# A change to a kernel

A Trainium2 kernel in Tile for eight cores. Each change is traced through the code before it is run; then its result is given, and at the end why.

## The inputs

From the reference program:

~~~python
kernel_name = 'mk_perceiver_d1_seqx_r4_b7184f'
~~~

The reference program's inputs, by name, type and shape, before any split over the cores:

~~~text
x: bfloat16 [1, 256, 256]
ctx_768: bfloat16 [1, 4096, 192]
L0_xattn_Wq: bfloat16 [256, 1024]
L0_xattn_Wk: bfloat16 [192, 1024]
L0_xattn_Wv: bfloat16 [192, 1024]
L0_xattn_Wo: bfloat16 [1024, 256]
L0_xattn_bo: bfloat16 [256]
L0_attn_w_attn: bfloat16 [256, 288]
L0_attn_w_proj: bfloat16 [256, 256]
L0_ffn_router_w: bfloat16 [256, 8]
L0_ffn_router_b: bfloat16 [8]
L0_ffn_routed_w1: bfloat16 [8, 256, 128]
L0_ffn_routed_w3: bfloat16 [8, 256, 128]
L0_ffn_routed_w2: bfloat16 [8, 128, 256]
L0_ffn_shared_w1: bfloat16 [2, 256, 128]
L0_ffn_shared_w3: bfloat16 [2, 256, 128]
L0_ffn_shared_w2: bfloat16 [2, 128, 256]
~~~

## The kernel

This version passes the check below.

~~~python
import concourse.bass as bass
from concourse import mybir
BF = mybir.dt.bfloat16
F32 = mybir.dt.float32
I32 = mybir.dt.int32
ACTF = mybir.ActivationFunctionType
ALU = mybir.AluOpType
AX = mybir.AxisListType
E = mybir.EngineType
NCORES = 8
T = 256
TOK = T // NCORES
EPS = 1e-5
NEG = -1e30
L_LO, L_HI = 1e-20, 1e20
def input_shard_spec():
    heads = (None, ("core_a", "core_b", "hbm"))
    return {"L0_xattn_Wq": heads, "L0_xattn_Wk": heads, "L0_xattn_Wv": heads}
def kernel(tc, ins, outs):
    nc = tc.nc
    x, ctx, out = ins["x"], ins["ctx_768"], outs[0]
    Wq, Wk, Wv = ins["L0_xattn_Wq"], ins["L0_xattn_Wk"], ins["L0_xattn_Wv"]
    Wo, bo = ins["L0_xattn_Wo"], ins["L0_xattn_bo"]
    Wa, Wp = ins["L0_attn_w_attn"], ins["L0_attn_w_proj"]
    RW, RB = ins["L0_ffn_router_w"], ins["L0_ffn_router_b"]
    groups = [list(range(NCORES))]
    with tc.manual_schedule(engines={E.PE, E.DVE, E.Activation, E.Pool, E.SP}), tc.sbuf_pool(name="const", bufs=1) as cp:
        def sb(shape, dt, name):
            return cp.tile(shape, dt, name=name)
        zz = sb([128, 512], BF, "zz")
        nc.vector.memset(zz[:], 0.0)
        xT = sb([128, 2, 256], BF, "xT")
        xt = sb([128, 2, 256], BF, "xt")
        nc.scalar.dma_start(out=xt[:], in_=x[0].rearrange("(t p) c -> p t c", p=128))
        nc.scalar.preload_act_table_set("natural_log_exp_and_others")
        ctxT = sb([128, 5, 2048], BF, "ctxT")
        pairs = ctx[0].rearrange("(n two) c -> n (two c)", two=2)
        def load_ctx(windows, lo, hi):
            c = 64 * windows.start
            nc.sync.dma_start_transpose(ctxT[:, windows, lo:hi], pairs[lo:hi, c:c + 128 * len(range(windows.start, windows.stop, 2))])
        even, odd = slice(0, 5, 2), slice(1, 4, 2)
        load_ctx(even, 0, 256)
        load_ctx(odd, 0, 512)
        load_ctx(even, 256, 512)
        for lo in (512, 1024, 1536):
            load_ctx(even, lo, lo + 512)
            load_ctx(odd, lo, lo + 512)
        nc.sync.dma_start_transpose(xT[:], x[0])
        def pieces(eng, w, name):
            t = sb([128, 3, 128], BF, name)
            for h in range(2):
                eng.dma_start(out=t[64 * h:64 * h + 64], in_=w[:, :].rearrange("(j p) n -> p j n", p=64))
            return t
        wk3 = pieces(nc.gpsimd, Wk, "wk3")
        wq = sb([128, 2, 128], BF, "wq")
        nc.gpsimd.dma_start(out=wq[:], in_=Wq.rearrange("(c p) n -> p c n", p=128))
        wv3 = pieces(nc.scalar, Wv, "wv3")
        ident = sb([128, 128], BF, "ident")
        nc.gpsimd.memset(ident[:], 0.0)
        nc.gpsimd.affine_select(out=ident[:], in_=ident[:], pattern=[[-1, 128]], base=0, channel_multiplier=1,
                                compare_op=ALU.not_equal, fill=1.0)
        ones = sb([128, 128], BF, "ones")
        nc.vector.memset(ones[:], 1.0 / 256)
        coff = sb([128, 128], BF, "coff")
        nc.vector.memset(coff[:], -1.0 / 256)
        cdiag = sb([128, 128], BF, "cdiag")
        nc.vector.tensor_tensor(out=cdiag[:], in0=ident[:], in1=ones[:], op=ALU.subtract)
        epsc = sb([128, 1], F32, "epsc")
        nc.vector.memset(epsc[:], EPS)
        vaug = sb([128, 8, 2, 2, 2, 65], BF, "vaug")
        nc.vector.memset(vaug[:].rearrange("p u e t h d -> p (u e t h) d")[:, :, 64:65], 1.0)
        v2aug = sb([128, 2, 17], BF, "v2aug")
        nc.vector.memset(v2aug[:], 1.0)
        halfi = sb([TOK, TOK], BF, "halfi")
        nc.vector.tensor_scalar(out=halfi[:], in0=ident[0:TOK, 0:TOK], scalar1=0.5, scalar2=None, op0=ALU.mult)
        one1 = sb([128, 128], BF, "one1")
        nc.vector.memset(one1[:], 1.0)
        maskf = sb([128, 2, 256], BF, "maskf")
        nc.gpsimd.memset(maskf[:], 0.0)
        nc.gpsimd.affine_select(out=maskf[:], in_=maskf[:], pattern=[[-128, 2], [1, 256]], base=0, channel_multiplier=-1,
                                compare_op=ALU.is_ge, fill=NEG)
        hm = sb([128, 8, TOK], BF, "hm")
        nc.gpsimd.memset(hm[:], 1.0)
        nc.gpsimd.affine_select(out=hm[:], in_=hm[:], pattern=[[-16, 8], [0, TOK]], base=0, channel_multiplier=1,
                                compare_op=ALU.is_ge, fill=0.0)
        nc.gpsimd.affine_select(out=hm[:], in_=hm[:], pattern=[[16, 8], [0, TOK]], base=15, channel_multiplier=-1,
                                compare_op=ALU.is_ge, fill=0.0)
        cmove = sb([128, 2, 2, 128], BF, "cmove")
        nc.gpsimd.memset(cmove[:], -1.0 / 256)
        for c in range(2):
            for m in range(2):
                nc.gpsimd.affine_select(out=cmove[:, c, m], in_=cmove[:, c, m], pattern=[[-2, 128]], base=128 * c - m,
                                        channel_multiplier=1, compare_op=ALU.not_equal, fill=1.0 - 1.0 / 256)
        bob = sb([128, 2], BF, "bob")
        nc.sync.dma_start(out=bob[:], in_=bo.rearrange("(p m) -> p m", m=2))
        bor = sb([1, 256], BF, "bor")
        nc.sync.dma_start(out=bor[:], in_=bo.rearrange("(o n) -> o n", o=1))
        wo = sb([128, 8, 256], BF, "wo")
        nc.sync.dma_start(out=wo[:], in_=Wo.rearrange("(r p) n -> p r n", p=128))
        wa = sb([128, 2, 288], BF, "wa")
        nc.sync.dma_start(out=wa[:], in_=Wa.rearrange("(p c) n -> p c n", c=2))
        wp = sb([64, 4, 256], BF, "wp")
        for g in range(4):
            nc.sync.dma_start(out=wp[g * 16:(g + 1) * 16, :, :], in_=Wp[g * 64:(g + 1) * 64, :].rearrange("(h d) n -> d h n", d=16))
        rwb = sb([128, 2, 8], BF, "rwb")
        nc.sync.dma_start(out=rwb[:], in_=RW.rearrange("(p c) e -> p c e", c=2))
        rbb = sb([TOK, 8], BF, "rbb")
        nc.sync.dma_start(out=rbb[:], in_=RB.rearrange("(o e) -> o e", o=1).to_broadcast([TOK, 8]))
        w1 = sb([128, 10, 2, 128], BF, "w1")
        w3 = sb([128, 10, 2, 128], BF, "w3")
        w2 = sb([128, 10, 256], BF, "w2")
        for wt, n in ((w1, "w1"), (w3, "w3")):
            for lo, hi, kind in ((0, 8, "routed"), (8, 10, "shared")):
                nc.sync.dma_start(out=wt[:, lo:hi].rearrange("p e c h -> p e (c h)"),
                                  in_=ins["L0_ffn_%s_%s" % (kind, n)].rearrange("e (p c) h -> p e (c h)", c=2))
        nc.sync.dma_start(out=w2[:, 0:8, :], in_=ins["L0_ffn_routed_w2"].rearrange("e p n -> p e n"))
        nc.sync.dma_start(out=w2[:, 8:10, :], in_=ins["L0_ffn_shared_w2"].rearrange("e p n -> p e n"))
        kT = sb([128, 2, 2048], BF, "kT")
        qT = sb([128, 256], BF, "qT")
        oT = sb([128, 256], BF, "oT")
        oall = sb([128, 8, TOK], BF, "oall")
        x1b = sb([128, 2, TOK], BF, "x1b")
        xall = sb([128, 2, 8, TOK], BF, "xall")
        ob = sb([TOK, 256], BF, "ob")
        oball = sb([TOK, 8, 256], BF, "oball")
        okc = sb([TOK, 2], BF, "okc")
        okall = sb([TOK, 8, 2], BF, "okall")
        okm = sb([1, 1], F32, "okm")
        redo = sb([1, 1], I32, "redo")
        masko = sb([128, 2, TOK], BF, "masko")
        xo = sb([128, 2, TOK], BF, "xo")
        wom = sb([128, 8], BF, "wom")
        wpm = sb([64, 4], BF, "wpm")
        wkr = sb([128, 2, 8, 16], BF, "wkr")
        rwf = sb([128, 2, 8], F32, "rwf")
        rbf = sb([TOK, 8], F32, "rbf")
        def prepare():
            pid = nc.gpsimd.partition_id()
            nc.gpsimd.tensor_copy(masko[:], maskf[:, :, bass.ds(pid * TOK, TOK)])
            nc.gpsimd.tensor_copy(xo[:], xT[:, :, bass.ds(pid * TOK, TOK)])
            t = sb([128, 8, 128], F32, "rowsum")
            nc.gpsimd.tensor_tensor(out=t[:], in0=wo[:, :, 0:128], in1=wo[:, :, 128:256], op=ALU.add)
            n = 64
            while n:
                nc.gpsimd.tensor_tensor(out=t[:, :, 0:n], in0=t[:, :, 0:n], in1=t[:, :, n:2 * n], op=ALU.add)
                n //= 2
            nc.gpsimd.tensor_scalar(out=wom[:], in0=t[:, :, 0], scalar1=-1.0 / 256, scalar2=None, op0=ALU.mult)
            nc.gpsimd.tensor_scalar(out=wkr[:], in0=wa[:, :, 256:272].unsqueeze(2).to_broadcast([128, 2, 8, 16]), scalar1=0.25,
                                    scalar2=None, op0=ALU.mult)
            nc.gpsimd.tensor_copy(rwf[:], rwb[:])
            nc.gpsimd.tensor_copy(rbf[:], rbb[:])
            wps = sb([64, 4], F32, "wps")
            nc.vector.tensor_reduce(out=wps[:], in_=wp[:], axis=AX.X, op=ALU.add)
            nc.vector.tensor_scalar(out=wpm[:], in0=wps[:], scalar1=-1.0 / 256, scalar2=None, op0=ALU.mult)
        BANK = 2048
        def bank(pool, shape, b, name, dt=F32):
            return pool.tile(shape, dt, name=name, offset=b * BANK)
        def rsqrt(dst, src):
            nc.scalar.activation(dst, src, ACTF.Ln, bias=epsc[:])
            nc.scalar.activation(dst, dst, ACTF.Exp, scale=-0.5)
        def normalise(avs, onorm, name):
            rl = sb([128, 2, 2], F32, "rl" + name)
            nc.vector.reciprocal(rl[:], avs[:, :, :, 64])
            nc.vector.tensor_tensor(out=onorm[:].rearrange("p q h d -> p h q d"), in0=avs[:, :, :, 0:64],
                                    in1=rl[:].unsqueeze(3).to_broadcast([128, 2, 2, 64]), op=ALU.mult)
        on = sb([128, 2, 2, 64], BF, "on")
        avs = sb([128, 2, 2, 65], F32, "avs")
        def transpose_out(pool, b):
            otp = bank(pool, [128, 256], b, "otp%d" % b, BF)
            for qt in range(2):
                nc.tensor.transpose(otp[:, qt * 128:(qt + 1) * 128], on[:, qt].rearrange("p a d -> p (a d)"), ident[:])
            nc.vector.tensor_copy(oT[:], otp[:])
        def count_bad(dst, l, shape, name):
            ge = sb(shape, F32, name + "g")
            nc.vector.tensor_scalar(out=ge[:], in0=l, scalar1=L_LO, scalar2=None, op0=ALU.is_ge)
            le = sb(shape, F32, name + "e")
            nc.vector.tensor_scalar(out=le[:], in0=l, scalar1=L_HI, scalar2=None, op0=ALU.is_le)
            nc.vector.tensor_tensor(out=ge[:], in0=ge[:], in1=le[:], op=ALU.mult)
            nc.vector.tensor_reduce(out=dst, in_=ge[:], axis=AX.X, op=ALU.min)
        ok = sb([128, 2], BF, "ok")
        def cross_fast(pa):
            with tc.sbuf_pool(name="wrk", bufs=10) as wk:
                def pair(n):
                    return [bank(pa, [128, 512], 2 + i, "%s%d" % (n, i)) for i in range(2)]
                st0, st1 = pair("st")
                spare = bank(pa, [128, 512], 1, "spare")
                def warm(n, t=spare):
                    for _ in range(n):
                        nc.tensor.matmul(t[:], zz[:, 0:128], zz[:], start=True, stop=True)
                warm(8)
                st6 = sb([128, 2, 6], F32, "st6")
                mv = sb([128, 2, 2], F32, "mv")
                for t in range(2):
                    nc.vector.bn_stats(out=st6[:, t], in_=xt[:, t])
                for t in range(2):
                    nc.vector.bn_aggr(out=mv[:, t], in_=st6[:, t])
                rstd = sb([128, 2], F32, "rstd")
                rsqrt(rstd[:], mv[:, :, 1])
                xn = sb([128, 2, 256], BF, "xn")
                xnT = sb([128, 2, 256], BF, "xnT")
                xps = [bank(pa, [128, 256], 4 + 2 * c, "xps%d" % c, BF) for c in range(2)]
                for t in range(2):
                    nc.vector.tensor_scalar(out=xn[:, t], in0=xt[:, t], scalar1=mv[:, t, 0:1], scalar2=rstd[:, t:t + 1],
                                            op0=ALU.subtract, op1=ALU.mult)
                    for c in range(2):
                        nc.tensor.transpose(xps[c][:, t * 128:(t + 1) * 128], xn[:, t, c * 128:(c + 1) * 128], ident[:])
                nc.vector.tensor_copy(xnT[:, 0], xps[0][:])
                nc.scalar.copy(xnT[:, 1], xps[1][:])
                kv_ps = {}
                def project(u, ps):
                    project_k(u, ps)
                    project_v(u, ps)
                def project_k(u, ps):
                    kv_ps[u] = ps
                    for j in range(3):
                        for eo in range(2):
                            r = slice(64 * eo, 64 * eo + 64)
                            nc.tensor.matmul(ps[eo][:, 0:256], wk3[r, j, :], ctxT[r, 2 * eo + j, u * 256:(u + 1) * 256],
                                             start=(j == 0), stop=False, skip_group_check=True)
                def project_v(u, ps):
                    for t in range(2):
                        for j in range(3):
                            for eo in range(2):
                                r = slice(64 * eo, 64 * eo + 64)
                                n = u * 256 + 128 * t
                                nc.tensor.matmul(ps[eo][:, 256 + 128 * t:384 + 128 * t], ctxT[r, 2 * eo + j, n:n + 128], wv3[r, j, :],
                                                 start=False, stop=(j == 2 and t == 1), skip_group_check=True)
                def kvp(u):
                    t = bank(pa, [128, 2, 512], 0, "kvp%d" % u)
                    return [t[:, 0], t[:, 1], t]
                def evac_k(u):
                    n = slice(u * 256, (u + 1) * 256)
                    if len(kv_ps[u]) == 3:
                        nc.vector.tensor_copy(kT[:, :, n], kv_ps[u][2][:, :, 0:256])
                    else:
                        for eo in range(2):
                            nc.vector.tensor_copy(kT[:, eo, n], kv_ps[u][eo][:, 0:256])
                def evac_v(u):
                    dst = vaug[:, u].rearrange("p e t h d -> p e (t h) d")[:, :, :, 0:64]
                    if len(kv_ps[u]) == 3:
                        nc.vector.tensor_copy(dst, kv_ps[u][2][:, :, 256:512].rearrange("p e (b d) -> p e b d", d=64))
                    else:
                        for eo in range(2):
                            nc.vector.tensor_copy(dst[:, eo], kv_ps[u][eo][:, 256:512].rearrange("p (b d) -> p b d", d=64))
                sc, P = {}, {}
                def scores(k):
                    sc[k] = bank(pa, [128, 2, 2, 256], 4 + 2 * (k % 2), "sc%d" % k)
                    for eo in range(2):
                        for h in range(2):
                            r = slice(64 * h, 64 * h + 64)
                            nc.tensor.matmul(sc[k][:, h, eo], kT[r, eo, k * 128:(k + 1) * 128], qT[r, :], start=True, stop=True, skip_group_check=True)
                    P[k] = wk.tile([128, 2, 2, 256], BF, name="P")
                    nc.scalar.activation(P[k][:], sc[k][:], ACTF.Exp, scale=0.125)
                def attend(k):
                    for eo in range(2):
                        for h in range(2):
                            for qt in range(2):
                                for rt in range(2 if k < 14 else 1):
                                    r = slice(64 * rt, 64 * rt + 64) if k < 14 else slice(0, 128)
                                    first = k == 0 and eo == 0 and h == 0 and qt == 0
                                    last = k == (15 if rt == 0 else 13) and eo == 1 and h == 1 and qt == 1
                                    nc.tensor.matmul(avv[rt][:, h, qt], P[k][r, h, eo, qt * 128:(qt + 1) * 128], vaug[r, k // 2, eo, k % 2, h, :],
                                                     start=first, stop=last, skip_group_check=True)
                kv0 = kvp(0)
                project_k(0, kv0)
                for c in range(2):
                    nc.tensor.matmul(st1[:, 0:256], wq[:, c, :], xnT[:, c, :], start=(c == 0), stop=(c == 1))
                nc.scalar.copy(qT[:], st1[:, 0:256])
                for t in range(2):
                    nc.vector.tensor_copy(kT[:, :, t * 128:(t + 1) * 128], kv_ps[0][2][:, :, t * 128:(t + 1) * 128])
                scores(0)
                scores(1)
                project_v(0, kv0)
                project(1, pair("kvq"))
                evac_k(1)
                evac_v(0)
                scores(2)
                project(2, kvp(2))
                evac_v(1)
                evac_k(2)
                evac_v(2)
                scores(3)
                project(3, pair("kvr"))
                evac_k(3)
                evac_v(3)
                avv = [t[:, 0:260].rearrange("p (h q d) -> p h q d", h=2, q=2) for t in pair("av")]
                def proj(u):
                    project(u, kvp(u))
                    evac_k(u)
                    evac_v(u)
                steps = {"s": scores, "p": proj, "a": attend}
                order = "s4 s5 p4 s6 a0 a1 s7 a2 a3 p5 s8 a4 s9 a5 s10 p6 s11 a6 a7 s12 a8 p7 s13 a9 a10 s14 a11 s15 a12 a13 a14 a15"
                for o in order.split():
                    steps[o[0]](int(o[1:]))
                prepare()
                av1 = sb([128, 2, 2, 65], F32, "av1")
                nc.vector.tensor_copy(av1[:], avv[1])
                nc.vector.tensor_tensor(out=avs[:], in0=avv[0], in1=av1[:], op=ALU.add)
                normalise(avs, on, "f")
                state = pre(pa, "f")
                warm(1, bank(pa, [128, 512], 1, "spare2"))
                transpose_out(pa, 3)
                return state
        def cross_exact(xa):
            with tc.sbuf_pool(name="xw", bufs=2) as xw:
                dg = sb([128, 2, 2, 128], BF, "dgx")
                for h in range(2):
                    r = slice(64 * h, 64 * h + 64)
                    for qt in range(2):
                        mp = sb([128, 8], F32, "mp%d%d" % (h, qt))
                        for i in range(8):
                            s = bank(xa, [128, 512], i % 2, "xs%d%d%d" % (h, qt, i))
                            nc.tensor.matmul(s[:], qT[r, qt * 128:(qt + 1) * 128], kT[r, i // 4, (i % 4) * 512:(i % 4) * 512 + 512],
                                             start=True, stop=True)
                            nc.vector.tensor_reduce(out=mp[:, i:i + 1], in_=s[:], axis=AX.X, op=ALU.max)
                        nm = sb([128, 1], F32, "nm%d%d" % (h, qt))
                        nc.vector.tensor_reduce(out=nm[:], in_=mp[:], axis=AX.X, op=ALU.max)
                        nc.vector.tensor_scalar(out=dg[:, h, qt], in0=ident[:], scalar1=nm[:], scalar2=-1.0, op0=ALU.mult, op1=ALU.mult)
                avx = bank(xa, [128, 512], 2, "avx")
                avv = avx[:, 0:260].rearrange("p (h q d) -> p h q d", h=2, q=2)
                for k in range(16):
                    sc = bank(xa, [128, 2, 2, 256], 4, "xsc%d" % k)
                    for h in range(2):
                        r = slice(64 * h, 64 * h + 64)
                        for eo in range(2):
                            nc.tensor.matmul(sc[:, h, eo], one1[:], dg[:, h].rearrange("p q n -> p (q n)"),
                                             start=(eo == 0), stop=False, skip_group_check=True)
                        for eo in range(2):
                            nc.tensor.matmul(sc[:, h, eo], kT[r, eo, k * 128:(k + 1) * 128], qT[r, :], start=False, stop=True, skip_group_check=True)
                    P = xw.tile([128, 2, 2, 256], BF, name="xP")
                    nc.scalar.activation(P[:], sc[:], ACTF.Exp, scale=0.125)
                    for eo in range(2):
                        for h in range(2):
                            for qt in range(2):
                                i = (eo * 2 + h) * 2 + qt
                                nc.tensor.matmul(avv[:, h, qt], P[:, h, eo, qt * 128:(qt + 1) * 128], vaug[:, k // 2, eo, k % 2, h, :],
                                                 start=(k == 0 and i == 0), stop=(k == 15 and i == 7), skip_group_check=True)
                nc.vector.tensor_copy(avs[:], avv)
                normalise(avs, on, "x")
                transpose_out(xa, 0)
                return pre(xa, "x")
        def pre(pb, nm_):
            s2 = [bank(pb, [128, 512], 4 + kc, "s2%d%s" % (kc, nm_)) for kc in range(2)]
            X = bank(pb, [128, 2, TOK], 6, "X" + nm_)
            O = bank(pb, [TOK, 256], 7, "O" + nm_)
            for kc in range(2):
                nc.tensor.matmul(s2[kc][:], ident[:], masko[:, kc:kc + 1, :].to_broadcast([128, 16, TOK]), start=True, stop=False, skip_group_check=True)
            for m in range(2):
                for c in range(2):
                    nc.tensor.matmul(X[:, m], cmove[:, c, m], xo[:, c, :], start=(m == 0 and c == 0), stop=False, skip_group_check=True)
                    nc.tensor.matmul(X[:, m], (cdiag if c == m else coff)[:], bob[:, c:c + 1].to_broadcast([128, TOK]),
                                     start=False, stop=False, skip_group_check=True)
            for c in range(2):
                nc.tensor.matmul(O[:, c * 128:(c + 1) * 128], xo[:, c, :], ident[:], start=(c == 0), stop=False, skip_group_check=True)
            nc.tensor.matmul(O[:], one1[0:1, 0:TOK], bor[:], start=False, stop=False, skip_group_check=True)
            return s2, X, O
        def rest(cc, pb, exact, state):
            nm_ = "x" if exact else "f"
            s2, X, O = state
            def st(shape, dt, name):
                return sb(shape, dt, name + nm_)
            banks = {"a": 3, "b": 2, "c": 0, "d": 1}
            used = []
            def ps(shape, tag, dt=F32):
                used.append(tag)
                return bank(pb, shape, banks[tag], "t%d%s" % (len(used), nm_), dt)
            def warm(n, tag):
                D = ps([128, 512], tag)
                for _ in range(n):
                    nc.tensor.matmul(D[:], zz[:, 0:128], zz[:], start=True, stop=True)
            def residual(lo, hi):
                for r in range(lo, hi):
                    nc.tensor.matmul(O[:], oall[:, r, :], wo[:, r, :], start=False, stop=False, skip_group_check=True)
            if True:
                cc.remote_dma_broadcast_einops(oall[:], oT[:].rearrange("p (s c) -> p s c", s=8), remote_sem=cc.sems[0],
                                               rearrange="R p S c -> S p R c")
                warm(4, "d")
                if not exact:
                    count_bad(ok[:, 0:1], avs[:, :, :, 64].rearrange("p h q -> p (h q)"), [128, 4], "cb")
                cc.wait_inc(cc.sems[0], 16, acquire=[oall[:]])
                for r in range(8):
                    nc.tensor.matmul(X[:], wom[:, r:r + 1].to_broadcast([128, 128]), oall[:, r:r + 1, :].to_broadcast([128, 2, TOK]),
                                     start=False, stop=False, skip_group_check=True)
                    for m in range(2):
                        nc.tensor.matmul(X[:, m], wo[:, r, m:256:2], oall[:, r, :], start=False, stop=(r == 7), skip_group_check=True)
                nc.vector.tensor_copy(x1b[:], X[:])
                cc.remote_dma_broadcast_einops(xall[:], x1b[:], remote_sem=cc.sems[1], repeat="R p b c -> S p b R c")
                warm(1, "d")
                sq1 = st([128, 2, TOK], BF, "sq1")
                nc.vector.tensor_tensor(out=sq1[:], in0=x1b[:], in1=x1b[:], op=ALU.mult)
                qp = ps([128, 2, TOK], "a")
                for m in range(2):
                    for c in range(2):
                        nc.tensor.matmul(qp[:, m], wa[:, c, m * 128:(m + 1) * 128], x1b[:, c, :], start=(m == 0 and c == 0), stop=(c == 1), skip_group_check=True)
                v1 = ps([128, TOK], "b")
                for c in range(2):
                    nc.tensor.matmul(v1[:], ones[:], sq1[:, c, :], start=(c == 0), stop=(c == 1))
                rs1 = st([128, TOK], F32, "rs1")
                rsqrt(rs1[:], v1[:])
                warm(2, "d")
                qs = st([128, 2, TOK], BF, "qs")
                nc.vector.tensor_tensor(out=qs[:], in0=qp[:], in1=rs1[:].unsqueeze(1).to_broadcast([128, 2, TOK]), op=ALU.mult)
                qb2 = st([128, 2, 8, TOK], BF, "qb2")
                for m in range(2):
                    nc.vector.tensor_tensor(out=qb2[:, m], in0=hm[:], in1=qs[:, m:m + 1, :].to_broadcast([128, 8, TOK]), op=ALU.mult)
                cc.wait_inc(cc.sems[1], 16, acquire=[xall[:]])
                xa_ = [xall[:, c].rearrange("p r n -> p (r n)") for c in range(2)]
                kp = ps([128, 256], "c")
                for c in range(2):
                    nc.tensor.matmul(kp[:], wkr[:, c].rearrange("p r d -> p (r d)"), xa_[c], start=(c == 0), stop=(c == 1))
                sqa = st([128, 2, 256], BF, "sqa")
                nc.scalar.activation(sqa[:], xall[:].rearrange("p c r n -> p c (r n)"), ACTF.Square)
                vp = ps([128, 2, 16], "d")
                for kc in range(2):
                    for c in range(2):
                        nc.tensor.matmul(vp[:, kc], xa_[c][:, kc * 128:(kc + 1) * 128], wa[:, c, 272:288], start=(kc == 0 and c == 0), stop=(c == 1), skip_group_check=True)
                kT2 = st([128, 256], BF, "kT2")
                rsk = st([128, 2], F32, "rsk")
                vk = ps([128, 2], "b")
                for kc in range(2):
                    for c in range(2):
                        nc.tensor.matmul(vk[:, kc:kc + 1], sqa[:, c, kc * 128:(kc + 1) * 128], ones[:, 0:1], start=(kc == 0 and c == 0), stop=(c == 1), skip_group_check=True)
                if exact:
                    vr = ps([128, 256], "a")
                    for c in range(2):
                        nc.tensor.matmul(vr[:], ones[:], sqa[:, c, :], start=(c == 0), stop=(c == 1))
                    rsr = st([128, 256], F32, "rsr")
                    rsqrt(rsr[:], vr[:])
                    nc.vector.tensor_tensor(out=kT2[:], in0=kp[:], in1=rsr[:], op=ALU.mult)
                    dg2 = st([128, 4, 128], BF, "dg2")
                    mask4 = st([128, 2, 4, TOK], BF, "mask4")
                    nc.vector.tensor_copy(mask4[:], masko[:].unsqueeze(2).to_broadcast([128, 2, 4, TOK]))
                    for g in range(4):
                        sn = ps([128, 256], "c")
                        nc.tensor.matmul(sn[:], qb2[:, g // 2, (g % 2) * 4:(g % 2) * 4 + 4].rearrange("p h q -> p (h q)"), kT2[:], start=True, stop=False, skip_group_check=True)
                        for kc in range(2):
                            nc.tensor.matmul(sn[:, kc * 128:(kc + 1) * 128], mask4[:, kc].rearrange("p h q -> p (h q)"), ident[:], start=False, stop=True, skip_group_check=True)
                        n2 = st([128, 1], F32, "n2%d" % g)
                        nc.vector.tensor_reduce(out=n2[:], in_=sn[:], axis=AX.X, op=ALU.max)
                        nc.vector.tensor_scalar(out=dg2[:, g], in0=ident[:], scalar1=n2[:], scalar2=-1.0, op0=ALU.mult, op1=ALU.mult)
                    for kc in range(2):
                        nc.tensor.matmul(s2[kc][:], one1[:], dg2[:].rearrange("p g n -> p (g n)"), start=False, stop=False, skip_group_check=True)
                else:
                    nc.vector.tensor_copy(kT2[:], kp[:])
                rsqrt(rsk[:], vk[:])
                P2 = st([128, 2, 512], BF, "P2")
                for kc in range(2):
                    for m in range(2):
                        nc.tensor.matmul(s2[kc][:, m * 256:(m + 1) * 256], kT2[:, kc * 128:(kc + 1) * 128],
                                         qb2[:, m].rearrange("p h q -> p (h q)"), start=False, stop=(m == 1), skip_group_check=True)
                    nc.scalar.activation(P2[:, kc], s2[kc][:], ACTF.Exp, scale=1.0 if exact else rsk[:, kc:kc + 1])
                residual(0, 4)
                nc.vector.tensor_tensor(out=v2aug[:, :, 0:16], in0=vp[:], in1=rsk[:].unsqueeze(2).to_broadcast([128, 2, 16]), op=ALU.mult)
                av2 = ps([128, 4, 17], "a")
                for kc in range(2):
                    for g in range(4):
                        nc.tensor.matmul(av2[:, g], P2[:, kc, g * 128:(g + 1) * 128], v2aug[:, kc, :], start=(kc == 0 and g == 0),
                                         stop=(kc == 1 and g == 3), skip_group_check=True)
                residual(4, 8)
                rl2 = st([128, 4], F32, "rl2")
                nc.vector.reciprocal(rl2[:], av2[:, :, 16])
                if not exact:
                    check_l2 = lambda: count_bad(ok[:, 1:2], av2[:, :, 16], [128, 4], "sb")
                yn = st([128, 4, 16], BF, "yn")
                nc.vector.tensor_tensor(out=yn[:], in0=av2[:, :, 0:16], in1=rl2[:].unsqueeze(2).to_broadcast([128, 4, 16]), op=ALU.mult)
                ytp = ps([64, 128], "b", BF)
                nc.tensor.transpose(ytp[:], yn[:].rearrange("p g d -> p (g d)"), ident[:])
                yT = st([64, 4, TOK], BF, "yT")
                nc.vector.tensor_copy(yT[:].rearrange("p h q -> p (h q)"), ytp[:])
                for h in range(4):
                    nc.tensor.matmul(X[:], wpm[:, h:h + 1].to_broadcast([64, 128]), yT[:, h:h + 1, :].to_broadcast([64, 2, TOK]),
                                     start=False, stop=False, skip_group_check=True)
                    for m in range(2):
                        nc.tensor.matmul(X[:, m], wp[:, h, m:256:2], yT[:, h, :], start=False, stop=(h == 3), skip_group_check=True)
                if not exact:
                    check_l2()
                    okp = ps([TOK, 2], "a")
                    nc.tensor.matmul(okp[:], one1[:, 0:TOK], ok[:], start=True, stop=True)
                    nc.scalar.copy(okc[:], okp[:])
                    cc.remote_dma_broadcast_einops(okall[:], okc[:], remote_sem=cc.sems[3], repeat="R p c -> S p R c")
                x2b = st([128, 2, TOK], BF, "x2b")
                nc.vector.tensor_copy(x2b[:], X[:])
                sq2 = st([128, 2, TOK], BF, "sq2")
                nc.vector.tensor_tensor(out=sq2[:], in0=x2b[:], in1=x2b[:], op=ALU.mult)
                x2f = st([128, 2, TOK], F32, "x2f")
                nc.vector.tensor_copy(x2f[:], X[:])
                H1 = ps([128, 10, TOK], "c")
                H3 = ps([128, 10, TOK], "d")
                v2 = ps([128, TOK + 1], "a")
                def up(hp, wt, es):
                    for e in es:
                        for c in range(2):
                            nc.tensor.matmul(hp[:, e], wt[:, e, c, :], x2b[:, c, :], start=(e == 0 and c == 0), stop=(c == 1), skip_group_check=True)
                up(H1, w1, range(0, 5))
                for c in range(2):
                    nc.tensor.matmul(v2[:, 0:TOK], ones[:], sq2[:, c, :], start=(c == 0), stop=(c == 1), skip_group_check=True)
                nc.tensor.matmul(v2[:, TOK:TOK + 1], zz[:, 0:128], ones[:, 0:1], start=False, stop=False, skip_group_check=True)
                for c in range(2):
                    nc.tensor.matmul(v2[0:TOK, TOK:TOK + 1], sq2[:, c, :], ones[:, 0:1], start=False, stop=(c == 1), skip_group_check=True)
                lgp = ps([TOK, 8], "b")
                for c in range(2):
                    nc.tensor.matmul(lgp[:], x2f[:, c, :], rwf[:, c, :], start=(c == 0), stop=(c == 1))
                up(H1, w1, range(5, 10))
                up(H3, w3, range(10))
                for h in range(4):
                    nc.tensor.matmul(O[:], yT[:, h, :], wp[:, h, :], start=False, stop=False, skip_group_check=True)
                rs2 = st([128, TOK + 1], F32, "rs2")
                rsqrt(rs2[:], v2[:])
                nc.scalar.preload_act_table_set("silu_and_others")
                rsb = rs2[:, 0:TOK].unsqueeze(1).to_broadcast([128, 10, TOK])
                lg = st([TOK, 8], F32, "lg")
                nc.vector.scalar_tensor_tensor(out=lg[:], in0=lgp[:], scalar=rs2[0:TOK, TOK:TOK + 1], in1=rbf[:], op0=ALU.mult, op1=ALU.add)
                mx = st([TOK, 8], F32, "mx")
                nc.vector.max(out=mx[:], in_=lg[:])
                mid = st([TOK, 1], F32, "mid")
                nc.vector.tensor_scalar(out=mid[:], in0=mx[:, 0:1], scalar1=mx[:, 1:2], scalar2=-0.5, op0=ALU.add, op1=ALU.mult)
                h1 = st([128, 10, TOK], F32, "h1")
                nc.vector.tensor_tensor(out=h1[:], in0=H1[:], in1=rsb, op=ALU.mult)
                th = st([TOK, 8], F32, "th")
                nc.scalar.activation(th[:], lg[:], ACTF.Tanh, bias=mid[:])
                s1 = st([128, 10, TOK], BF, "s1")
                nc.scalar.activation(s1[:], h1[:], ACTF.Silu)
                msk = st([TOK, 8], F32, "msk")
                nc.vector.tensor_scalar(out=msk[:], in0=lg[:], scalar1=mx[:, 1:2], scalar2=None, op0=ALU.is_ge)
                h3 = st([128, 10, TOK], BF, "h3")
                nc.vector.tensor_tensor(out=h3[:], in0=H3[:], in1=rsb, op=ALU.mult)
                gt = st([TOK, 8], BF, "gt")
                nc.vector.scalar_tensor_tensor(out=gt[:], in0=th[:], scalar=1.0, in1=msk[:], op0=ALU.add, op1=ALU.mult)
                G = ps([128, 8, TOK], "b")
                for e in range(8):
                    nc.tensor.matmul(G[:, e], gt[:, e:e + 1].to_broadcast([TOK, 128]), halfi[:], start=(e == 0), stop=True, skip_group_check=True)
                hh = st([128, 10, TOK], BF, "hh")
                u = st([128, 8, TOK], BF, "u")
                nc.vector.tensor_tensor(out=u[:], in0=s1[:, 0:8], in1=h3[:, 0:8], op=ALU.mult)
                nc.vector.tensor_tensor(out=hh[:, 8:10], in0=s1[:, 8:10], in1=h3[:, 8:10], op=ALU.mult)
                for i in range(2):
                    nc.vector.tensor_tensor(out=hh[:, 4 * i:4 * i + 4], in0=u[:, 4 * i:4 * i + 4], in1=G[:, 4 * i:4 * i + 4], op=ALU.mult)
                if not exact:
                    cc.wait_inc(cc.sems[3], 16, acquire=[okall[:]])
                    nc.vector.tensor_reduce(out=okm[:], in_=okall[0:1], axis=AX.XY, op=ALU.min)
                    nc.vector.tensor_scalar(out=redo[:], in0=okm[:], scalar1=127.5, scalar2=None, op0=ALU.is_lt)
                for e in (8, 9, 0, 1, 2, 3, 4, 5, 6, 7):
                    nc.tensor.matmul(O[:], hh[:, e, :], w2[:, e, :], start=False, stop=(e == 7), skip_group_check=True)
                nc.vector.tensor_copy(ob[:], O[:])
                cc.remote_dma_broadcast_einops(oball[:], ob[:], remote_sem=cc.sems[2], repeat="R p c -> S p R c")
                cc.wait_inc(cc.sems[2], 16, acquire=[oball[:]])
            nc.sync.dma_start(out=out[0].rearrange("(r p) c -> p r c", p=TOK), in_=oball[:])
        shared = [oall[:], xall[:], oball[:]]
        with tc.collective(replica_groups=groups, shared_outs=shared + [okall[:]], sems=4) as cc, tc.psum_pool(name="pp", bufs=1) as pp:
            rest(cc, pp, False, cross_fast(pp))
        flag = nc.values_load(redo[0:1, 0:1], min_val=0, max_val=1)
        with tc.If(flag > 0, preferred_fallthrough_block=False):
            with tc.collective(replica_groups=groups, shared_outs=shared, sems=3) as cc, tc.psum_pool(name="px", bufs=1) as pp:
                rest(cc, pp, True, cross_exact(pp))
~~~

## The check

Each version is built for the chip and then run in the instruction-level simulator with its race detector on. The run must end, and the outputs must be finite and agree with the reference within bounds. A version can fail by a data race, a semaphore race, a deadlock, NaN or inf, wrong values, a read of memory that it has not written, or a refusal by the build. The simulator fills memory that was never written with NaN and refuses most reads of bytes that still belong to an earlier tile. Tile gives a tile its slot at its first write; tiles of one tag take their slots in the order in which the code first writes them, while other ready work may be reordered; a deadlock over slots is found when the kernel is built.

## Change 1, to the kernel above

~~~diff
--- before.py
+++ after.py
@@ -31,20 +31,16 @@
         nc.vector.memset(zz[:], 0.0)
         xT = sb([128, 2, 256], BF, "xT")
         xt = sb([128, 2, 256], BF, "xt")
-        nc.scalar.dma_start(out=xt[:], in_=x[0].rearrange("(t p) c -> p t c", p=128))
+        nc.sync.dma_start(out=xt[:], in_=x[0].rearrange("(t p) c -> p t c", p=128))
         nc.scalar.preload_act_table_set("natural_log_exp_and_others")
         ctxT = sb([128, 5, 2048], BF, "ctxT")
         pairs = ctx[0].rearrange("(n two) c -> n (two c)", two=2)
         def load_ctx(windows, lo, hi):
             c = 64 * windows.start
             nc.sync.dma_start_transpose(ctxT[:, windows, lo:hi], pairs[lo:hi, c:c + 128 * len(range(windows.start, windows.stop, 2))])
-        even, odd = slice(0, 5, 2), slice(1, 4, 2)
-        load_ctx(even, 0, 256)
-        load_ctx(odd, 0, 512)
-        load_ctx(even, 256, 512)
-        for lo in (512, 1024, 1536):
-            load_ctx(even, lo, lo + 512)
-            load_ctx(odd, lo, lo + 512)
+        for lo in (0, 512, 1024, 1536):
+            load_ctx(slice(0, 5, 2), lo, lo + 512)
+            load_ctx(slice(1, 4, 2), lo, lo + 512)
         nc.sync.dma_start_transpose(xT[:], x[0])
         def pieces(eng, w, name):
             t = sb([128, 3, 128], BF, name)
@@ -54,7 +50,7 @@
         wk3 = pieces(nc.gpsimd, Wk, "wk3")
         wq = sb([128, 2, 128], BF, "wq")
         nc.gpsimd.dma_start(out=wq[:], in_=Wq.rearrange("(c p) n -> p c n", p=128))
-        wv3 = pieces(nc.scalar, Wv, "wv3")
+        wv3 = pieces(nc.gpsimd, Wv, "wv3")
         ident = sb([128, 128], BF, "ident")
         nc.gpsimd.memset(ident[:], 0.0)
         nc.gpsimd.affine_select(out=ident[:], in_=ident[:], pattern=[[-1, 128]], base=0, channel_multiplier=1,
@@ -64,7 +60,7 @@
         coff = sb([128, 128], BF, "coff")
         nc.vector.memset(coff[:], -1.0 / 256)
         cdiag = sb([128, 128], BF, "cdiag")
-        nc.vector.tensor_tensor(out=cdiag[:], in0=ident[:], in1=ones[:], op=ALU.subtract)
+        nc.gpsimd.tensor_tensor(out=cdiag[:], in0=ident[:], in1=ones[:], op=ALU.subtract)
         epsc = sb([128, 1], F32, "epsc")
         nc.vector.memset(epsc[:], EPS)
         vaug = sb([128, 8, 2, 2, 2, 65], BF, "vaug")
@@ -72,7 +68,7 @@
         v2aug = sb([128, 2, 17], BF, "v2aug")
         nc.vector.memset(v2aug[:], 1.0)
         halfi = sb([TOK, TOK], BF, "halfi")
-        nc.vector.tensor_scalar(out=halfi[:], in0=ident[0:TOK, 0:TOK], scalar1=0.5, scalar2=None, op0=ALU.mult)
+        nc.gpsimd.tensor_scalar(out=halfi[:], in0=ident[0:TOK, 0:TOK], scalar1=0.5, scalar2=None, op0=ALU.mult)
         one1 = sb([128, 128], BF, "one1")
         nc.vector.memset(one1[:], 1.0)
         maskf = sb([128, 2, 256], BF, "maskf")
@@ -207,6 +203,10 @@
                 nc.vector.tensor_copy(xnT[:, 0], xps[0][:])
                 nc.scalar.copy(xnT[:, 1], xps[1][:])
                 kv_ps = {}
+                def kpart(ps, eo):
+                    return ps[eo][0][:] if type(ps[eo]) is list else ps[eo][:, 0:256]
+                def vpart(ps, eo):
+                    return ps[eo][1][:] if type(ps[eo]) is list else ps[eo][:, 256:512]
                 def project(u, ps):
                     project_k(u, ps)
                     project_v(u, ps)
@@ -215,7 +215,7 @@
                     for j in range(3):
                         for eo in range(2):
                             r = slice(64 * eo, 64 * eo + 64)
-                            nc.tensor.matmul(ps[eo][:, 0:256], wk3[r, j, :], ctxT[r, 2 * eo + j, u * 256:(u + 1) * 256],
+                            nc.tensor.matmul(kpart(ps, eo), wk3[r, j, :], ctxT[r, 2 * eo + j, u * 256:(u + 1) * 256],
                                              start=(j == 0), stop=False, skip_group_check=True)
                 def project_v(u, ps):
                     for t in range(2):
@@ -223,7 +223,7 @@
                             for eo in range(2):
                                 r = slice(64 * eo, 64 * eo + 64)
                                 n = u * 256 + 128 * t
-                                nc.tensor.matmul(ps[eo][:, 256 + 128 * t:384 + 128 * t], ctxT[r, 2 * eo + j, n:n + 128], wv3[r, j, :],
+                                nc.tensor.matmul(vpart(ps, eo)[:, 128 * t:128 + 128 * t], ctxT[r, 2 * eo + j, n:n + 128], wv3[r, j, :],
                                                  start=False, stop=(j == 2 and t == 1), skip_group_check=True)
                 def kvp(u):
                     t = bank(pa, [128, 2, 512], 0, "kvp%d" % u)
@@ -234,14 +234,14 @@
                         nc.vector.tensor_copy(kT[:, :, n], kv_ps[u][2][:, :, 0:256])
                     else:
                         for eo in range(2):
-                            nc.vector.tensor_copy(kT[:, eo, n], kv_ps[u][eo][:, 0:256])
+                            nc.vector.tensor_copy(kT[:, eo, n], kpart(kv_ps[u], eo))
                 def evac_v(u):
                     dst = vaug[:, u].rearrange("p e t h d -> p e (t h) d")[:, :, :, 0:64]
                     if len(kv_ps[u]) == 3:
                         nc.vector.tensor_copy(dst, kv_ps[u][2][:, :, 256:512].rearrange("p e (b d) -> p e b d", d=64))
                     else:
                         for eo in range(2):
-                            nc.vector.tensor_copy(dst[:, eo], kv_ps[u][eo][:, 256:512].rearrange("p (b d) -> p b d", d=64))
+                            nc.vector.tensor_copy(dst[:, eo], vpart(kv_ps[u], eo).rearrange("p (b d) -> p b d", d=64))
                 sc, P = {}, {}
                 def scores(k):
                     sc[k] = bank(pa, [128, 2, 2, 256], 4 + 2 * (k % 2), "sc%d" % k)
@@ -261,20 +261,24 @@
                                     last = k == (15 if rt == 0 else 13) and eo == 1 and h == 1 and qt == 1
                                     nc.tensor.matmul(avv[rt][:, h, qt], P[k][r, h, eo, qt * 128:(qt + 1) * 128], vaug[r, k // 2, eo, k % 2, h, :],
                                                      start=first, stop=last, skip_group_check=True)
-                kv0 = kvp(0)
+                def split(b, n):
+                    return [[pa.tile([128, 256], F32, name="%s%d%d" % (n, eo, h), offset=(b + eo) * BANK + 1024 * h)
+                             for h in range(2)] for eo in range(2)]
+                kv0 = split(0, "kva")
                 project_k(0, kv0)
                 for c in range(2):
                     nc.tensor.matmul(st1[:, 0:256], wq[:, c, :], xnT[:, c, :], start=(c == 0), stop=(c == 1))
                 nc.scalar.copy(qT[:], st1[:, 0:256])
-                for t in range(2):
-                    nc.vector.tensor_copy(kT[:, :, t * 128:(t + 1) * 128], kv_ps[0][2][:, :, t * 128:(t + 1) * 128])
+                evac_k(0)
                 scores(0)
+                kv1 = split(2, "kvb")
+                project_k(1, kv1)
+                evac_k(1)
                 scores(1)
                 project_v(0, kv0)
-                project(1, pair("kvq"))
-                evac_k(1)
                 evac_v(0)
                 scores(2)
+                project_v(1, kv1)
                 project(2, kvp(2))
                 evac_v(1)
                 evac_k(2)
~~~

### Trace

1. The diff, hunk by hunk.
- The `xt` load moves from the Activation queue to SP. The context transposes become four pairs of 512 rows into `ctxT`.
- `wv3` loads from the Pool queue.
- `cdiag` and `halfi` are computed on Pool instead of the Vector engine.
- `kpart` and `vpart` are added; `project_k`, `project_v`, `evac_k` and `evac_v` use them.
- `split(b, n)` makes four `[128, 256]` F32 PSUM tiles, two per bank. `kv0` is in banks 0-1 and `kv1` in banks 2-3. The order becomes project_k(0), evac_k(0), scores(0), project_k(1), evac_k(1), scores(1), project_v(0), evac_v(0), scores(2), project_v(1), project(2).

2. Does the new load loop cover `ctxT`? `slice(0, 5, 2)` gives windows 0, 2, 4, with c = 0 and 384 columns; `slice(1, 4, 2)` gives windows 1, 3, with c = 64 and 256 columns. With lo = 0, 512, 1024, 1536, each window gets rows 0 to 2047. The shapes equal those of the old later trips. The names `even` and `odd` have no other use. All transposes, that of `xT` included, stay on SP, so there is still a single transposing stream. The Trainium skill's page on DMA forbids two such streams in flight and says that a transpose beside ordinary DMAs needs nothing, so the plain `xt` load on SP is harmless.

3. Who writes `xt` and `wv3` before their first reads? `xt` is read by `bn_stats`, `wv3` by project_v. Both are tracked tiles written by a DMA, and the readers get waits whichever queue issued it. `pieces` still fills partitions 0:64 and 64:128.

4. Are the Pool operands legal? `cdiag` reads `ident` and `ones`, both bf16 in SBUF, and writes SBUF; `halfi` reads `ident[0:32, 0:32]`. Nothing is in PSUM. `ones` is memset by the Vector engine, a cross-engine dependency that Tile tracks. `ident` comes from Pool's `affine_select`, and both new operations read partition p to write partition p, so each Q7 core reads only its own partitions. The first users are in `pre` and late in `rest`, on PE, with tracked reads.

5. Do types and lengths select the right branch? `split` returns a list of two lists, so `len(kv_ps[0])` is 2 and the else branch runs; `type(ps[eo]) is list` holds, and `kpart` gives a [128, 256] access pattern. `kvp` returns three entries that are not lists, so the old slices apply. `pair` returns two tiles, also old slices. For t = 1, `vpart(ps, eo)[:, 128:256]` lies inside 256 columns. evac_v's `(b d)` with d = 64 gives b = 4, matching dst's merged `(t h)`.

6. Bank addresses: `kva00` at 0, `kva01` at 1024, `kva10` at 2048, `kva11` at 3072; `kvb` is at 4096, 5120, 6144, 7168. Each matmul writes 1024 bytes inside one bank. Row groups eo = 0 and eo = 1 write different banks, so no two row tiles meet in one.

7. Are the written-bits right for V, whose matmuls all have `start=False`? project_k(0) at j = 0 has start=True in banks 0 and 1. The PSUM page says that this clears the bits of the whole 2 KiB bank, so columns 256:512 are clear. Between it and project_v(0), PE writes st1 in bank 3, sc0 in banks 4-5, kvb K in banks 2-3 and sc1 in banks 6-7; none is in banks 0-1. So V's j = 0 overwrites and j = 1, 2 add, for t = 0 and t = 1 on separate columns. For kv1, the K start in banks 2-3 clears, then sc1, kva V and sc2 (banks 4-5) follow, and project_v(1) overwrites. No stale PSUM is added, though the V tile is a new tile whose first write has start=False.

8. Separate tiles share a bank now: does the tensor engine's V write meet the Vector engine's K read? Candidate pair: evac_k(0) reading `kva00`/`kva10`, project_v(0) writing `kva01`/`kva11`. Tracking within one tensor no longer joins them. But scores(0) reads `kT[r, eo, 0:128]` for both eo, written by both evac_k(0) copies, so PE waits for both. project_v(0) is later on PE, and matmuls start and complete in program order, as the TensorE page states. The conflict is closed by data flow.

9. The same pair for u = 1: evac_k(1) reads banks 2-3, then project_v(1) writes their V halves. scores(1) uses `kT` columns 128:256, from evac_k(0), so it does not order this. scores(2) reads `kT` columns 256:384 with both eo, from evac_k(1), and `scores(2)` precedes `project_v(1, kv1)`. That line closes it.

10. The reuse afterwards: project(2) writes banks 0-1 through `kvp2`, a tile that covers all four kva tiles, while evac_v(0) reads the V halves. `kvp2` takes its space at its first write, after the overlapping tiles are released, `kva01` and `kva11` included; their last reader is evac_v(0). `pair("kvr")` likewise covers the kvb tiles, read last by evac_v(1). `kvb` waits on st1, whose reader `nc.scalar.copy(qT[:], ...)` comes earlier.

11. Could slots deadlock, even if PSUM tiles were padded to a bank? `kva01` would then cover 1024 to 3072, meeting `kva00` and `kva10`, released after evac_k(0). `kva11` would reach 5120, meeting `kvb00`, released after evac_k(1). `kvb11` would reach 9216, meeting sc2, released after its exp. Each comes before the waiting write in code order, so no cycle forms.

12. Data for the moved scores: evac_k(0) now fills `kT` columns 0:256 for both eo; scores(0) and scores(1) read inside that. evac_v(0), evac_v(1) and evac_v(2) precede every attend.

13. Weighing: no certain fault appears. The riskiest new access is project_v(1) into banks that evac_k(1) reads through another tile; `scores(2)` before it, which reads that evacuation's `kT`, closes it. Remaining doubt lies in how half-bank tiles and a first write with start=False are treated. The forecast is a pass.

Verdict before the run: it passes the check (chance of passing: 82 in 100).

### Result

The version was refused by the build.

~~~text
AssertionError: offset=1024 for "kva01" in pool "pp" must be at least 0 and a multiple of 2048, the PSUM bank size
~~~

## Trying a fix

The message says that a tile placed by offset in pool "pp" must start at a multiple of 2048, and that "kva01" asks for 1024. `split(0, "kva")` computes `(b + eo) * BANK + 1024 * h`; with eo = 0 and h = 1 that is 1024. The same term gives 3072 for "kva11", and 5120 and 7168 for "kvb01" and "kvb11", so half of the tiles would be refused. A repair has to keep K and V in the two halves of one bank, because kva, kvb and the score tiles of banks 4 to 7 already take all eight banks. `split` is the place for it: one `[128, 512]` tile per bank through `bank`, with its column slices 0:256 and 256:512 returned in the list form that `kpart` and `vpart` expect.

~~~diff
--- before.py
+++ after.py
@@ -263,6 +263,6 @@
                                                      start=first, stop=last, skip_group_check=True)
                 def split(b, n):
-                    return [[pa.tile([128, 256], F32, name="%s%d%d" % (n, eo, h), offset=(b + eo) * BANK + 1024 * h)
-                             for h in range(2)] for eo in range(2)]
+                    tiles = [bank(pa, [128, 512], b + eo, "%s%d" % (n, eo)) for eo in range(2)]
+                    return [[t[:, 256 * h:256 * h + 256] for h in range(2)] for t in tiles]
                 kv0 = split(0, "kva")
                 project_k(0, kv0)
~~~

Every offset becomes 0, 2048, 4096 or 6144. K and V of a bank are in one tile again, so the V matmuls also wait for the K evacuation directly; that evacuation stands earlier in the code, so no cycle forms. `kvp2` and `kvr` first write after `evac_v(0)` and `evac_v(1)`. The small risks are `[:]` on an access pattern instead of a tile, and a second fault among the moved loads and Pool operations. A pass is likely. Chance of passing: 88 in 100.

The patched version passed the check.

The run confirms that whole-bank tiles with column slices pass the check; the patched version was not run on a chip. The patch cures the fault for the check. It gives up the separate tiles for K and V. "A repair has to keep K and V in the two halves of one bank" is false: `evac_k` precedes `project_v`, so whole-bank V tiles could follow the K tiles on the same banks. No hunk was tested alone.

## Why change 1 failed

The deciding rule is printed in the message: in this PSUM pool an explicit `offset` must be a non-negative multiple of the bank size, so no tile may begin inside a bank. The kernel before the change placed its PSUM tiles only through `bank`, whose `offset=b * BANK` is always aligned, and reached the second half of a bank by slicing columns. `split` called `pa.tile` directly and lost that protection.

On a chip. The build refuses this version, so no program exists and nothing reaches a chip.

The trace in hindsight. Step 6 missed the fault. Its addresses are right, and it wrote "`kva01` at 1024". "Each matmul writes 1024 bytes" is true of the K matmuls only: a V matmul writes 128 F32 columns, 512 bytes. The step checked only that each matmul stays inside one bank and that the two row groups write different banks, not whether the pool accepts the offset. Step 11 supposed padding ("even if PSUM tiles were padded to a bank") and asked only about slot deadlock. Every explicit offset in the passing code is `b * BANK`, which pointed at bank granularity before the run, although the exact assertion is printed only in the message.

Step 11's range follows from its supposition, but a tile that starts at 1024 cannot exist. Steps 8 to 10 argued about tiles that the build never makes, so they could not decide this version. Step 7's account of the written-bits goes by bank and column, and it still holds for the patched version, where V lies in the same columns of the same banks.

Step 13 named half-bank tiles as remaining doubt and still forecast a pass. Its "no certain fault appears" was false, since the offset is a certain fault, and `project_v(1)` was not the riskiest point.

To carry over. When a change gives PSUM tiles explicit offsets, evaluate every offset and check that it is a multiple of 2048; two tiles of this pool cannot be placed side by side within one bank.
